# A change to a kernel

A Trainium2 kernel in Tile for eight cores. Each change is traced through the code before it is run; then its result is given, and at the end why.

## The inputs

From the reference program:

~~~python
kernel_name = 'mk_early_fusion_d1_tok_img768_r4_7822e2'
~~~

The reference program's inputs, by name, type and shape, before any split over the cores:

~~~text
x: bfloat16 [32, 3, 224, 224]
txt: bfloat16 [32, 128, 192]
L0_tok_W_lin: bfloat16 [192, 768]
L0_tok_b_lin: bfloat16 [192]
L0_tok_cls_token: bfloat16 [1, 192]
L0_attn_qkv_w: bfloat16 [3, 192, 192]
L0_attn_c_proj_w: bfloat16 [192, 192]
L0_ffn_shared_gate: bfloat16 [192, 384]
L0_ffn_shared_up: bfloat16 [192, 384]
L0_ffn_shared_down: bfloat16 [384, 192]
L0_ffn_routed_gate: bfloat16 [3, 192, 384]
L0_ffn_routed_up: bfloat16 [3, 192, 384]
L0_ffn_routed_down: bfloat16 [3, 384, 192]
L0_ffn_router_w: bfloat16 [192, 3]
L0_ffn_routing_bias: bfloat16 [3]
~~~

## The kernel

This version passes the check below.

~~~python
import numpy as np
import ml_dtypes
import concourse.bass as bass
from concourse import mybir
BF = mybir.dt.bfloat16
F32 = mybir.dt.float32
ACTF = mybir.ActivationFunctionType
ALU = mybir.AluOpType
AX = mybir.AxisListType
NIMG = 4
T = 325
H = 192
NH = 12
DH = 16
def input_shard_spec():
    ax = ("core_a", "core_b", "hbm")
    return {"x": (ax, None, None, None), "txt": (ax, None, None)}
def _tables():
    freqs = (1.0 / 1024.0) ** np.linspace(0.0, 1.0, 4, dtype=np.float32)
    t = np.arange(384, dtype=np.float32)
    th = t[:, None] * freqs[None, :]
    c, s = np.cos(th), np.sin(th)
    tab = np.stack([np.concatenate([c, c], 1), np.concatenate([s, -s], 1)], 1)
    tab = tab.reshape(3, 128, 2, 8).transpose(1, 0, 2, 3)
    tri = (np.arange(128)[None, :] >= np.arange(128)[:, None]).astype(np.float32)
    return np.ascontiguousarray(tab).astype(ml_dtypes.bfloat16), tri.astype(ml_dtypes.bfloat16), np.eye(128).astype(ml_dtypes.bfloat16)
def kernel(tc, ins, outs):
    nc = tc.nc
    out = outs[0]
    x, txt = ins["x"], ins["txt"]
    tab_np, tri_np, eye_np = _tables()
    tab_d = nc.inline_tensor(tab_np, name="ropetab")
    tri_d = nc.inline_tensor(tri_np, name="tri")
    eye_d = nc.inline_tensor(eye_np, name="eye")
    from contextlib import ExitStack
    with ExitStack() as es:
        cp = es.enter_context(tc.sbuf_pool(name="consts", bufs=1))
        wk = es.enter_context(tc.sbuf_pool(name="work", bufs=2))
        ps = es.enter_context(tc.psum_pool(name="ps", bufs=1))
        def big(name):
            return ps.tile([128, 2, 512], F32, name=name, tag="big", bufs=2)
        def small(name):
            return ps.tile([128, 512], F32, name=name, tag="sm", bufs=4)
        def smallb(name):
            return ps.tile([128, 1024], BF, name=name, tag="sm", bufs=4)
        phase = {"pre": None, "insts": []}
        def nosync(a, b, why):
            tc.add_manual_dep(a.ins, b.ins.name, mybir.DependencyInfo(mybir.DependencyClass.NoSync, mybir.DependencyReason.DATA), reason=why)
        def act_phase(set_name):
            pre = nc.scalar.preload_act_table_set(set_name)
            for i in phase["insts"]:
                nosync(pre, i, "act phase end")
            if phase["pre"] is not None:
                nosync(pre, phase["pre"], "act phase order")
            phase["pre"], phase["insts"] = pre, []
        def act(*a, **k):
            i = nc.scalar.activation(*a, **k)
            nosync(i, phase["pre"], "act phase")
            phase["insts"].append(i)
            return i
        act_phase("natural_log_exp_and_others")
        xts = []
        def load_x(n, eng):
            xt = xts[n]
            for hf in range(2):
                wid = 224 - 8 * hf
                for c in range(3):
                    src = x[n, c].rearrange("(i q) w -> q i w", q=16)[:, :, 8 * hf:224]
                    dst = xt[c * 32 + hf:c * 32 + 32:2, 16:16 + 3136].rearrange("p (i w) -> p i w", w=224)[:, :, 0:wid]
                    eng[(hf * 3 + c) % len(eng)].dma_start(out=dst, in_=src)
        eye = cp.tile([128, 128], BF, name="eye_s")
        wl = cp.tile([96, 2, 768], BF, name="wl")
        for n in range(NIMG):
            xt = cp.tile([96, 4096], BF, name=f"xt{n}")
            xts.append(xt)
            nc.gpsimd.memset(xt[:, 0:16], 0.0)
            nc.gpsimd.memset(xt[:, 3152:4096], 0.0)
        nc.scalar.dma_start(out=wl[:], in_=ins["L0_tok_W_lin"].rearrange("(a p) k -> p a k", p=96))
        nc.scalar.dma_start(out=eye[:], in_=eye_d[:, :])
        load_x(0, [nc.sync])
        addt = cp.tile([128, NIMG, 3, H], BF, name="addt")
        blin = cp.tile([128, H], BF, name="blin")
        nc.scalar.dma_start(out=blin[:], in_=ins["L0_tok_b_lin"][:].unsqueeze(0).to_broadcast([128, H]))
        qkvw = cp.tile([96, 6, H], BF, name="qkvw")
        nc.scalar.dma_start(out=qkvw[:], in_=ins["L0_attn_qkv_w"].rearrange("k (a p) d -> p (k a) d", p=96))
        nc.vector.memset(addt[:, :, 2, :], 0.0)
        nc.vector.tensor_copy(addt[:, :, 0:2, :], blin[:].unsqueeze(1).unsqueeze(1).to_broadcast([128, NIMG, 2, H]))
        for n in range(NIMG):
            nc.scalar.dma_start(out=addt[0:1, n, 0, :], in_=ins["L0_tok_cls_token"][:, :])
            nc.scalar.dma_start(out=addt[69:128, n, 1, :], in_=txt[n, 0:59, :])
            nc.scalar.dma_start(out=addt[0:69, n, 2, :], in_=txt[n, 59:128, :])
        tab = cp.tile([128, 3, 2, 8], BF, name="tab")
        nc.sync.dma_start(out=tab[:], in_=tab_d[:, :, :, :])
        load_x(1, [nc.sync])
        wp = cp.tile([96, 2, H], BF, name="wp")
        nc.sync.dma_start(out=wp[:], in_=ins["L0_attn_c_proj_w"].rearrange("(a p) f -> p a f", p=96))
        rw = cp.tile([64, 3, 3], BF, name="rw")
        nc.sync.dma_start(out=rw[:], in_=ins["L0_ffn_router_w"].rearrange("(c p) e -> p c e", p=64))
        rb = cp.tile([128, 3], BF, name="rb")
        nc.sync.dma_start(out=rb[:], in_=ins["L0_ffn_routing_bias"][:].unsqueeze(0).to_broadcast([128, 3]))
        wgu = cp.tile([128, 4, 3, 384], BF, name="wgu")
        wd = cp.tile([128, 4, 3, H], BF, name="wd")
        for e in range(4):
            g_ = ins["L0_ffn_shared_gate"][:, :] if e == 0 else ins["L0_ffn_routed_gate"][e - 1]
            u_ = ins["L0_ffn_shared_up"][:, :] if e == 0 else ins["L0_ffn_routed_up"][e - 1]
            d_ = ins["L0_ffn_shared_down"][:, :] if e == 0 else ins["L0_ffn_routed_down"][e - 1]
            nc.sync.dma_start(out=wgu[0:64, e], in_=g_.rearrange("(c p) i -> p c i", p=64))
            nc.sync.dma_start(out=wgu[64:128, e, 0:2], in_=u_[64:192].rearrange("(c p) i -> p c i", p=64))
            nc.sync.dma_start(out=wgu[64:128, e, 2], in_=u_[0:64])
            nc.sync.dma_start(out=wd[:, e], in_=d_.rearrange("(c p) o -> p c o", p=128))
        load_x(2, [nc.sync])
        load_x(3, [nc.sync])
        epsl = cp.tile([128, 1], F32, name="epsl")
        nc.vector.memset(epsl[:], 1e-5)
        epsr = cp.tile([128, 1], F32, name="epsr")
        nc.vector.memset(epsr[:], 1.1920928955078125e-07)
        qkp = []
        vau = []
        mines = []
        for b in range(3):
            t_ = cp.tile([128, 24, 32], BF, name=f"qkp{b}")
            nc.gpsimd.memset(t_[:], 0.0)
            qkp.append(t_)
        for b in range(2):
            t_ = cp.tile([128, 3, NH, 17], BF, name=f"vau{b}")
            nc.gpsimd.memset(t_[:], 1.0)
            vau.append(t_)
        for n in range(NIMG):
            t_ = cp.tile([128, 3, H], BF, name=f"mine{n}")
            nc.gpsimd.memset(t_[64:128, 2, :], 0.0)
            mines.append(t_)
        h1s = []
        for b in range(2):
            t_ = cp.tile([128, 3, H], F32, name=f"h1_{b}")
            nc.gpsimd.memset(t_[64:128, 2, :], 0.0)
            h1s.append(t_)
        wlT = cp.tile([96, 8, H], BF, name="wlT")
        for s4 in range(2):
            pt_ = smallb("wlps")
            pv = pt_[:96, 0:768].rearrange("p (s o) -> p s o", s=4)
            for s in range(4):
                for a in range(2):
                    src = wl[:, a, :].rearrange("o (q s) -> o s q", s=8)[:, s4 * 4 + s]
                    nc.tensor.transpose(pv[:, s, a * 96:(a + 1) * 96], src, eye[:96, :96])
            nc.vector.tensor_copy(wlT[:, s4 * 4:(s4 + 1) * 4, :], pv)
        wqT = cp.tile([128, 3, 288], BF, name="wqT")
        wpT = cp.tile([128, 2, H], BF, name="wpT")
        def weights2():
            pt_ = smallb("wqps")
            pq = pt_[:, 0:864].rearrange("p (c f) -> p c f", c=3)
            for c in range(3):
                for i, f in enumerate((0, 1, 4)):
                    nc.tensor.transpose(pq[0:64, c, i * 96:(i + 1) * 96], qkvw[:, f, c * 64:(c + 1) * 64], eye[:96, :96])
                cu = (c + 1) % 3
                for i, f in enumerate((2, 3, 5)):
                    nc.tensor.transpose(pq[64:128, c, i * 96:(i + 1) * 96], qkvw[:, f, cu * 64:(cu + 1) * 64], eye[:96, :96])
            nc.scalar.copy(wqT[:], pq)
        def weights3():
            pt_ = smallb("wpps")
            for b in range(2):
                for a in range(2):
                    nc.tensor.transpose(pt_[:, b * H + a * 96:b * H + a * 96 + 96], wp[:, a, 64 * b:64 * b + 128], eye[:96, :96])
            nc.vector.tensor_copy(wpT[:], pt_[:, 0:384].rearrange("p (b o) -> p b o", b=2))
            nc.vector.memset(wpT[0:64, 1, :], 0.0)
        st8 = [dict() for _ in range(NIMG)]
        def ln_stats(hsrc, nm):
            mv = wk.tile([128, 3, 2], F32, name="mv" + nm)
            for j in range(3):
                st = wk.tile([128, 6], F32, name="st" + nm, bufs=4)
                nc.vector.bn_stats(st[:], hsrc[:, j, :])
                nc.vector.bn_aggr(mv[:, j, :], st[:])
            rstd = wk.tile([128, 3], F32, name="rstd" + nm)
            act(rstd[:], mv[:, :, 1], ACTF.Ln, bias=epsl[:])
            act(rstd[:], rstd[:], ACTF.Exp, scale=-0.5)
            return mv, rstd
        def ln_T(hsrc, mv, rstd, j, xnT, nm):
            xn = wk.tile([128, 256], BF, name="xn" + nm, bufs=3)
            nc.vector.tensor_scalar(xn[:, 0:H], hsrc[:, j, :], mv[:, j, 0:1], rstd[:, j:j + 1], ALU.subtract, ALU.mult)
            nc.vector.tensor_copy(xn[:, H:256], xn[:, 0:64])
            tp = smallb("xnps")
            for c in range(3):
                nc.tensor.transpose(tp[:, c * 128:(c + 1) * 128], xn[:, c * 64:c * 64 + 128], eye[:])
            nc.any.tensor_copy(xnT[:, :, j * 128:(j + 1) * 128], tp[:, 0:384].rearrange("p (c t) -> p c t", c=3))
        def stage_a(n):
            S = st8[n]
            xt = xts[n]
            h = cp.tile([128, 3, H], BF, name=f"h{n}")
            S["h"] = h
            for j in range(2):
                hp = small("hp")
                for s in range(8):
                    lhsT = xt[:, j * 2048:(j + 1) * 2048].rearrange("p (m s) -> p s m", s=16)[:, s, :]
                    nc.tensor.matmul(hp[:, 0:H], lhsT, wlT[:, s, :], start=(s == 0), stop=(s == 7))
                nc.vector.tensor_tensor(h[:, j, :], hp[:, 0:H], addt[:, n, j, :], ALU.add)
                yield
            nc.gpsimd.tensor_copy(h[:, 2, :], addt[:, n, 2, :])
            mv, rstd = ln_stats(h, "a")
            yield
            xnT = wk.tile([128, 3, 384], BF, name="xnTa")
            qT = wk.tile([128, 3, 384], BF, name="qT")
            kT = wk.tile([128, 3, 384], BF, name="kT")
            S["qT"], S["kT"] = qT, kT
            va = vau[n % 2]
            for j in range(3):
                ln_T(h, mv, rstd, j, xnT, "a")
                yield
            for j in range(3):
                qv = big("qv")
                for c in range(3):
                    nc.tensor.matmul(qv[:, 0, 0:288], xnT[0:64, c, j * 128:(j + 1) * 128], wqT[0:64, c, :], start=(c == 0), stop=(c == 2))
                    nc.tensor.matmul(qv[:, 1, 0:288], xnT[64:128, c, j * 128:(j + 1) * 128], wqT[64:128, c, :], start=(c == 0), stop=(c == 2))
                sq = wk.tile([128, 2, H], F32, name="sq")
                act(sq[:], qv[:, :, 0:H], ACTF.Square)
                nc.any.tensor_copy(va[:, j, :, 0:16].rearrange("p (a h) d -> p a h d", a=2), qv[:, :, H:288].rearrange("p a (h d) -> p a h d", d=16))
                rs = wk.tile([128, 24], F32, name="rs", bufs=3)
                nc.vector.tensor_reduce(rs[:], sq[:].rearrange("p a (h d) -> p (a h) d", d=16), AX.X, ALU.add)
                act(rs[:], rs[:], ACTF.Ln, scale=1.0 / 16.0, bias=epsr[:])
                act(rs[:], rs[:], ACTF.Exp, scale=-0.5)
                yield
                qk = qkp[(3 * n + j) % 3]
                nc.vector.tensor_tensor(qk[:, :, 0:16].rearrange("p (a h) d -> p a h d", a=2), qv[:, :, 0:H].rearrange("p a (h d) -> p a h d", d=16), rs[:].rearrange("p (a h) -> p a h", a=2).unsqueeze(3).to_broadcast([128, 2, 12, 16]), ALU.mult)
                xv = qk[:, :, 0:16].rearrange("p h (a b) -> p h a b", a=2)
                t1 = wk.tile([128, 24, 2, 4], BF, name="t1")
                t2 = wk.tile([128, 24, 2, 4], BF, name="t2")
                cosb = tab[:, j, 0, :].rearrange("p (a b) -> p a b", a=2).unsqueeze(1).to_broadcast([128, 24, 2, 4])
                sinb = tab[:, j, 1, :].rearrange("p (a b) -> p a b", a=2).unsqueeze(1).to_broadcast([128, 24, 2, 4])
                nc.vector.tensor_tensor(t1[:], xv[:, :, :, 0:4], cosb, ALU.mult)
                nc.vector.tensor_tensor(t2[:], xv[:, :, ::-1, 0:4], sinb, ALU.mult)
                nc.vector.tensor_tensor(xv[:, :, :, 0:4], t1[:], t2[:], ALU.add)
                yield
                tp = smallb("qkT")
                for b in range(6):
                    nc.tensor.transpose(tp[:, b * 128:(b + 1) * 128], qk[:, 4 * b:4 * b + 4, :].rearrange("p h d -> p (h d)"), eye[:])
                nc.any.tensor_copy(qT[:, :, j * 128:(j + 1) * 128], tp[:, 0:384].rearrange("p (b t) -> p b t", b=3))
                nc.any.tensor_copy(kT[:, :, j * 128:(j + 1) * 128], tp[:, 384:768].rearrange("p (b t) -> p b t", b=3))
                yield
        def stage_b(n):
            S = st8[n]
            qT, kT, h, va = S["qT"], S["kT"], S["h"], vau[n % 2]
            at = wk.tile([128, 3, NH, 16], BF, name="at")
            offs = (0, 325, 522)
            for b in range(3):
                pts = []
                for pr in range(2):
                    pt = wk.tile([128, 2, 592], BF, name="pt", bufs=4)
                    pts.append(pt)
                    s0 = big("sc")
                    for q in range(2):
                        g = 2 * pr + q
                        rows = slice(32 * g, 32 * g + 32)
                        nc.tensor.matmul(s0[:, q, 0:325], kT[rows, b, 0:128], qT[rows, b, 0:325], start=True, stop=True)
                    act(pt[:, :, 0:325], s0[:, :, 0:325], ACTF.Exp, scale=0.12)
                    s1 = big("sc")
                    for q in range(2):
                        g = 2 * pr + q
                        rows = slice(32 * g, 32 * g + 32)
                        nc.tensor.matmul(s1[:, q, 0:197], kT[rows, b, 128:256], qT[rows, b, 128:325], start=True, stop=True)
                        nc.tensor.matmul(s1[:, q, 197:266], kT[rows, b, 256:384], qT[rows, b, 256:325], start=True, stop=True)
                    act(pt[:, :, 325:591], s1[:, :, 0:266], ACTF.Exp, scale=0.12)
                    for o, w in ((0, 128), (325, 128), (522, 69)):
                        nc.gpsimd.affine_select(out=pt[:, :, o:o + w], in_=pt[:, :, o:o + w], compare_op=ALU.is_ge, fill=0.0, base=0, pattern=[[0, 2], [1, w]], channel_multiplier=-1)
                    yield
                av = small("av")
                avv = av[:, 0:204].rearrange("p (j g d) -> p j g d", j=3, g=4)
                for j in range(3):
                    m = 128 if j < 2 else 69
                    for g in range(4):
                        for sb in range(j + 1):
                            o = offs[sb] + 128 * (j - sb)
                            nc.tensor.matmul(avv[0:m, j, g, :], pts[g // 2][:, g % 2, o:o + m], va[:, sb, 4 * b + g, :], start=(sb == 0), stop=(sb == j))
                rc = wk.tile([128, 3, 4], F32, name="rc")
                nc.vector.reciprocal(rc[:, 0:2], avv[:, 0:2, :, 16])
                nc.vector.reciprocal(rc[0:69, 2], avv[0:69, 2, :, 16])
                nc.vector.tensor_tensor(at[:, 0:2, 4 * b:4 * b + 4, :], avv[:, 0:2, :, 0:16], rc[:, 0:2].unsqueeze(3).to_broadcast([128, 2, 4, 16]), ALU.mult)
                nc.vector.tensor_tensor(at[0:69, 2, 4 * b:4 * b + 4, :], avv[0:69, 2, :, 0:16], rc[0:69, 2].unsqueeze(2).to_broadcast([69, 4, 16]), ALU.mult)
                yield
            h1 = h1s[n % 2]
            S["h1"] = h1
            for j in range(3):
                m = 128 if j < 2 else 69
                tp = smallb("aT")
                for k in range(2):
                    nc.tensor.transpose(tp[:, k * 128:k * 128 + m], at[0:m, j, 4 * k:4 * k + 8, :].rearrange("p h d -> p (h d)"), eye[0:m, 0:m])
                aT = wk.tile([128, 2, 128], BF, name="aT", bufs=3)
                nc.any.tensor_copy(aT[:, :, 0:m], tp[:, 0:256].rearrange("p (k t) -> p k t", k=2)[:, :, 0:m])
                cpz = small("cps")
                for k in range(2):
                    nc.tensor.matmul(cpz[0:m, 0:H], aT[:, k, 0:m], wpT[:, k, :], start=(k == 0), stop=(k == 1))
                nc.vector.tensor_tensor(h1[0:m, j, :], cpz[0:m, 0:H], h[0:m, j, :], ALU.add)
                yield
            mv, rstd = ln_stats(h1, "b")
            x2T = wk.tile([128, 3, 384], BF, name="xnTb")
            S["x2T"] = x2T
            for j in range(3):
                ln_T(h1, mv, rstd, j, x2T, "b")
                yield
            lg = small("lg")
            for j in range(3):
                for c in range(3):
                    nc.tensor.matmul(lg[:, 3 * j:3 * j + 3], x2T[0:64, c, j * 128:(j + 1) * 128], rw[:, c, :], start=(c == 0), stop=(c == 2))
            pr_ = wk.tile([128, 3, 3], F32, name="prob")
            nc.vector.tensor_tensor(pr_[:], lg[:, 0:9].rearrange("p (j e) -> p j e", e=3), rb[:].unsqueeze(1).to_broadcast([128, 3, 3]), ALU.add)
            act(pr_[:], pr_[:], ACTF.Exp, scale=-1.0)
            nc.vector.tensor_scalar(pr_[:], pr_[:], 1.0, None, ALU.add)
            nc.vector.reciprocal(pr_[:], pr_[:])
            yield
            cm = wk.tile([128, 3, 3], F32, name="cm")
            nc.vector.tensor_tensor(cm[:, :, 0:2], pr_[:, :, 0:2], pr_[:, :, 1:3], ALU.is_lt)
            nc.vector.tensor_tensor(cm[:, :, 2], pr_[:, :, 0], pr_[:, :, 2], ALU.is_lt)
            d0 = wk.tile([128, 3, 3], F32, name="d0")
            nc.vector.tensor_tensor(d0[:, :, 0], cm[:, :, 0], cm[:, :, 2], ALU.mult)
            nc.vector.scalar_tensor_tensor(d0[:, :, 1], cm[:, :, 0], 0.0, cm[:, :, 1], ALU.is_equal, ALU.mult)
            nc.vector.tensor_tensor(d0[:, :, 2], d0[:, :, 0], d0[:, :, 1], ALU.add)
            nc.vector.tensor_scalar(d0[:, :, 2], d0[:, :, 2], -1.0, 1.0, ALU.mult, ALU.add)
            keep = wk.tile([128, 3, 3], F32, name="keep")
            nc.vector.scalar_tensor_tensor(keep[:], d0[:], 0.0, pr_[:], ALU.is_equal, ALU.mult)
            tot = wk.tile([128, 3], F32, name="tot")
            nc.vector.tensor_reduce(tot[:], keep[:], AX.X, ALU.add)
            nc.vector.reciprocal(tot[:], tot[:])
            wrt = wk.tile([128, 3, 3], BF, name="wrt")
            nc.vector.tensor_tensor(wrt[:], keep[:], tot[:].unsqueeze(2).to_broadcast([128, 3, 3]), ALU.mult)
            wB = wk.tile([128, 3, 384], BF, name="wB")
            S["wB"] = wB
            yield
            for e in range(3):
                wps = small("wps")
                for j in range(3):
                    nc.tensor.matmul(wps[:, j * 128:(j + 1) * 128], wrt[:, j, e:e + 1].to_broadcast([128, 128]), eye[:], start=True, stop=True)
                nc.any.tensor_copy(wB[:, e, :], wps[:, 0:384])
                yield
        def stage_g(n):
            S = st8[n]
            x2T, wB = S["x2T"], S["wB"]
            hT = wk.tile([128, 12, 325], BF, name="hT")
            S["hT"] = hT
            for e in range(4):
                for it in range(3):
                    gu = big("gu")
                    for c in range(3):
                        nc.tensor.matmul(gu[:, 0, 0:325], wgu[0:64, e, c, it * 128:(it + 1) * 128], x2T[0:64, c, 0:325], start=(c == 0), stop=(c == 2))
                        nc.tensor.matmul(gu[:, 1, 0:325], wgu[64:128, e, c, it * 128:(it + 1) * 128], x2T[64:128, c, 0:325], start=(c == 0), stop=(c == 2))
                    sg = wk.tile([128, 325], BF, name="sg", bufs=4)
                    act(sg[:], gu[:, 0, 0:325], ACTF.Silu)
                    if e > 0:
                        sw = wk.tile([128, 325], BF, name="sw", bufs=4)
                        nc.gpsimd.tensor_tensor(sw[:], sg[:], wB[:, e - 1, 0:325], ALU.mult)
                        sg = sw
                    nc.vector.tensor_tensor(hT[:, 3 * e + it, :], sg[:], gu[:, 1, 0:325], ALU.mult)
                    yield
        def stage_d(n):
            S = st8[n]
            hT, h1, mine = S["hT"], S["h1"], mines[n]
            for j in range(3):
                m = 128 if j < 2 else 69
                dp = small("dp")
                for k in range(12):
                    nc.tensor.matmul(dp[0:m, 0:H], hT[:, k, j * 128:j * 128 + m], wd[:, k // 3, k % 3, :], start=(k == 0), stop=(k == 11))
                nc.vector.tensor_tensor(mine[0:m, j, :], dp[0:m, 0:H], h1[0:m, j, :], ALU.add)
                yield
            every = cp.tile([128, 8, 576], BF, name=f"every{n}")
            with tc.collective(replica_groups=[list(range(8))], shared_outs=[every[:]], sems=1) as cc:
                (recv,) = cc.sems
                cc.remote_dma_broadcast_einops(every[:], mine[:].rearrange("p j o -> p (j o)"), remote_sem=recv, repeat="R p f -> S p R f")
                cc.wait_inc(recv, 16, acquire=[every[:]])
            ov = out.rearrange("(r i) t o -> i t r o", i=NIMG)[n]
            for j in range(3):
                m = 128 if j < 2 else 69
                nc.sync.dma_start(out=ov[j * 128:j * 128 + m], in_=every[0:m, :, j * H:(j + 1) * H])
            yield
        def merge(*gens):
            import itertools
            steps = [(g, c) for g, c in gens]
            done = [0] * len(steps)
            live = set(range(len(steps)))
            while live:
                i = min(live, key=lambda k: ((done[k] + 0.5) / steps[k][1], k))
                try:
                    next(steps[i][0])
                    done[i] += 1
                except StopIteration:
                    live.discard(i)
        ga = stage_a(0)
        for _ in range(2):
            next(ga)
        weights2()
        weights3()
        merge((ga, 14))
        for n in range(NIMG):
            w = [(stage_b(n), 20)]
            if n > 0:
                w.append((stage_d(n - 1), 4))
            if n + 1 < NIMG:
                w.append((stage_a(n + 1), 16))
            merge(*w)
            act_phase("silu_and_others")
            merge((stage_g(n), 12))
            act_phase("natural_log_exp_and_others")
        merge((stage_d(NIMG - 1), 4))
~~~

## The check

Each version is built for the chip and then run in the instruction-level simulator with its race detector on. The run must end, and the outputs must be finite and agree with the reference within bounds. A version can fail by a data race, a semaphore race, a deadlock, NaN or inf, wrong values, a read of memory that it has not written, or a refusal by the build. The simulator fills memory that was never written with NaN and refuses most reads of bytes that still belong to an earlier tile. Tile gives a tile its slot at its first write; tiles of one tag take their slots in the order in which the code first writes them, while other ready work may be reordered; a deadlock over slots is found when the kernel is built.

## Change 1, to the kernel above

~~~diff
--- before.py
+++ after.py
@@ -38,11 +38,11 @@
         wk = es.enter_context(tc.sbuf_pool(name="work", bufs=2))
         ps = es.enter_context(tc.psum_pool(name="ps", bufs=1))
         def big(name):
-            return ps.tile([128, 2, 512], F32, name=name, tag="big", bufs=2)
+            return ps.tile([128, 2, 512], F32, name=name, tag="big", bufs=3)
         def small(name):
-            return ps.tile([128, 512], F32, name=name, tag="sm", bufs=4)
+            return ps.tile([128, 512], F32, name=name, tag="sm", bufs=2)
         def smallb(name):
-            return ps.tile([128, 1024], BF, name=name, tag="sm", bufs=4)
+            return ps.tile([128, 1024], BF, name=name, tag="sm", bufs=2)
         phase = {"pre": None, "insts": []}
         def nosync(a, b, why):
             tc.add_manual_dep(a.ins, b.ins.name, mybir.DependencyInfo(mybir.DependencyClass.NoSync, mybir.DependencyReason.DATA), reason=why)
@@ -74,26 +74,27 @@
             xt = cp.tile([96, 4096], BF, name=f"xt{n}")
             xts.append(xt)
             nc.gpsimd.memset(xt[:, 0:16], 0.0)
-            nc.gpsimd.memset(xt[:, 3152:4096], 0.0)
+            (nc.vector if n == 0 else nc.gpsimd).memset(xt[:, 3152:4096], 0.0)
         nc.scalar.dma_start(out=wl[:], in_=ins["L0_tok_W_lin"].rearrange("(a p) k -> p a k", p=96))
         nc.scalar.dma_start(out=eye[:], in_=eye_d[:, :])
-        load_x(0, [nc.sync])
+        load_x(0, [nc.sync, nc.sync, nc.scalar])
         addt = cp.tile([128, NIMG, 3, H], BF, name="addt")
         blin = cp.tile([128, H], BF, name="blin")
+        qkvw = cp.tile([96, 6, H], BF, name="qkvw")
         nc.scalar.dma_start(out=blin[:], in_=ins["L0_tok_b_lin"][:].unsqueeze(0).to_broadcast([128, H]))
-        qkvw = cp.tile([96, 6, H], BF, name="qkvw")
         nc.scalar.dma_start(out=qkvw[:], in_=ins["L0_attn_qkv_w"].rearrange("k (a p) d -> p (k a) d", p=96))
         nc.vector.memset(addt[:, :, 2, :], 0.0)
-        nc.vector.tensor_copy(addt[:, :, 0:2, :], blin[:].unsqueeze(1).unsqueeze(1).to_broadcast([128, NIMG, 2, H]))
-        for n in range(NIMG):
-            nc.scalar.dma_start(out=addt[0:1, n, 0, :], in_=ins["L0_tok_cls_token"][:, :])
-            nc.scalar.dma_start(out=addt[69:128, n, 1, :], in_=txt[n, 0:59, :])
-            nc.scalar.dma_start(out=addt[0:69, n, 2, :], in_=txt[n, 59:128, :])
+        nc.vector.tensor_copy(addt[:, 0, 0:2, :], blin[:].unsqueeze(1).to_broadcast([128, 2, H]))
+        nc.vector.tensor_copy(addt[:, 1:NIMG, 0:2, :], blin[:].unsqueeze(1).unsqueeze(1).to_broadcast([128, NIMG - 1, 2, H]))
+        nc.sync.dma_start(out=addt[0:1, :, 0, :], in_=ins["L0_tok_cls_token"][:, :].unsqueeze(1).to_broadcast([1, NIMG, H]))
+        nc.sync.dma_start(out=addt[69:128, :, 1, :], in_=txt[:, 0:59, :].rearrange("n t o -> t n o"))
+        nc.sync.dma_start(out=addt[0:69, :, 2, :], in_=txt[:, 59:128, :].rearrange("n t o -> t n o"))
         tab = cp.tile([128, 3, 2, 8], BF, name="tab")
-        nc.sync.dma_start(out=tab[:], in_=tab_d[:, :, :, :])
+        nc.scalar.dma_start(out=tab[:], in_=tab_d[:, :, :, :])
         load_x(1, [nc.sync])
         wp = cp.tile([96, 2, H], BF, name="wp")
-        nc.sync.dma_start(out=wp[:], in_=ins["L0_attn_c_proj_w"].rearrange("(a p) f -> p a f", p=96))
+        nc.scalar.dma_start(out=wp[:], in_=ins["L0_attn_c_proj_w"].rearrange("(a p) f -> p a f", p=96))
+        load_x(2, [nc.sync])
         rw = cp.tile([64, 3, 3], BF, name="rw")
         nc.sync.dma_start(out=rw[:], in_=ins["L0_ffn_router_w"].rearrange("(c p) e -> p c e", p=64))
         rb = cp.tile([128, 3], BF, name="rb")
@@ -103,17 +104,20 @@
         for e in range(4):
             g_ = ins["L0_ffn_shared_gate"][:, :] if e == 0 else ins["L0_ffn_routed_gate"][e - 1]
             u_ = ins["L0_ffn_shared_up"][:, :] if e == 0 else ins["L0_ffn_routed_up"][e - 1]
-            d_ = ins["L0_ffn_shared_down"][:, :] if e == 0 else ins["L0_ffn_routed_down"][e - 1]
             nc.sync.dma_start(out=wgu[0:64, e], in_=g_.rearrange("(c p) i -> p c i", p=64))
             nc.sync.dma_start(out=wgu[64:128, e, 0:2], in_=u_[64:192].rearrange("(c p) i -> p c i", p=64))
             nc.sync.dma_start(out=wgu[64:128, e, 2], in_=u_[0:64])
-            nc.sync.dma_start(out=wd[:, e], in_=d_.rearrange("(c p) o -> p c o", p=128))
-        load_x(2, [nc.sync])
+        nc.sync.dma_start(out=wd[:, 0], in_=ins["L0_ffn_shared_down"].rearrange("(c p) o -> p c o", p=128))
+        nc.sync.dma_start(out=wd[:, 1:4], in_=ins["L0_ffn_routed_down"].rearrange("e (c p) o -> p e c o", p=128))
         load_x(3, [nc.sync])
         epsl = cp.tile([128, 1], F32, name="epsl")
         nc.vector.memset(epsl[:], 1e-5)
         epsr = cp.tile([128, 1], F32, name="epsr")
         nc.vector.memset(epsr[:], 1.1920928955078125e-07)
+        cmh = cp.tile([128, 3], F32, name="cmh")
+        nc.vector.memset(cmh[:], -0.5)
+        cexp = cp.tile([128, 9], F32, name="cexp")
+        nc.vector.memset(cexp[:], 2.718281828459045)
         qkp = []
         vau = []
         mines = []
@@ -121,7 +125,7 @@
             t_ = cp.tile([128, 24, 32], BF, name=f"qkp{b}")
             nc.gpsimd.memset(t_[:], 0.0)
             qkp.append(t_)
-        for b in range(2):
+        for b in range(NIMG):
             t_ = cp.tile([128, 3, NH, 17], BF, name=f"vau{b}")
             nc.gpsimd.memset(t_[:], 1.0)
             vau.append(t_)
@@ -130,7 +134,7 @@
             nc.gpsimd.memset(t_[64:128, 2, :], 0.0)
             mines.append(t_)
         h1s = []
-        for b in range(2):
+        for b in range(NIMG):
             t_ = cp.tile([128, 3, H], F32, name=f"h1_{b}")
             nc.gpsimd.memset(t_[64:128, 2, :], 0.0)
             h1s.append(t_)
@@ -170,8 +174,12 @@
                 nc.vector.bn_stats(st[:], hsrc[:, j, :])
                 nc.vector.bn_aggr(mv[:, j, :], st[:])
             rstd = wk.tile([128, 3], F32, name="rstd" + nm)
-            act(rstd[:], mv[:, :, 1], ACTF.Ln, bias=epsl[:])
-            act(rstd[:], rstd[:], ACTF.Exp, scale=-0.5)
+            if nm == "a":
+                act(rstd[:], mv[:, :, 1], ACTF.Ln, bias=epsl[:])
+                act(rstd[:], rstd[:], ACTF.Exp, scale=-0.5)
+            else:
+                nc.gpsimd.tensor_scalar(rstd[:], mv[:, :, 1], 1e-5, None, ALU.add)
+                nc.gpsimd.tensor_tensor(rstd[:], rstd[:], cmh[:], ALU.pow)
             return mv, rstd
         def ln_T(hsrc, mv, rstd, j, xnT, nm):
             xn = wk.tile([128, 256], BF, name="xn" + nm, bufs=3)
@@ -196,11 +204,11 @@
             nc.gpsimd.tensor_copy(h[:, 2, :], addt[:, n, 2, :])
             mv, rstd = ln_stats(h, "a")
             yield
-            xnT = wk.tile([128, 3, 384], BF, name="xnTa")
-            qT = wk.tile([128, 3, 384], BF, name="qT")
-            kT = wk.tile([128, 3, 384], BF, name="kT")
+            xnT = wk.tile([128, 3, 384], BF, name="xnTa", bufs=3)
+            qT = wk.tile([128, 3, 384], BF, name="qT", bufs=3)
+            kT = wk.tile([128, 3, 384], BF, name="kT", bufs=3)
             S["qT"], S["kT"] = qT, kT
-            va = vau[n % 2]
+            va = vau[n]
             for j in range(3):
                 ln_T(h, mv, rstd, j, xnT, "a")
                 yield
@@ -210,7 +218,7 @@
                     nc.tensor.matmul(qv[:, 0, 0:288], xnT[0:64, c, j * 128:(j + 1) * 128], wqT[0:64, c, :], start=(c == 0), stop=(c == 2))
                     nc.tensor.matmul(qv[:, 1, 0:288], xnT[64:128, c, j * 128:(j + 1) * 128], wqT[64:128, c, :], start=(c == 0), stop=(c == 2))
                 sq = wk.tile([128, 2, H], F32, name="sq")
-                act(sq[:], qv[:, :, 0:H], ACTF.Square)
+                nc.scalar.activation(sq[:], qv[:, :, 0:H], ACTF.Square)
                 nc.any.tensor_copy(va[:, j, :, 0:16].rearrange("p (a h) d -> p a h d", a=2), qv[:, :, H:288].rearrange("p a (h d) -> p a h d", d=16))
                 rs = wk.tile([128, 24], F32, name="rs", bufs=3)
                 nc.vector.tensor_reduce(rs[:], sq[:].rearrange("p a (h d) -> p (a h) d", d=16), AX.X, ALU.add)
@@ -236,8 +244,8 @@
                 yield
         def stage_b(n):
             S = st8[n]
-            qT, kT, h, va = S["qT"], S["kT"], S["h"], vau[n % 2]
-            at = wk.tile([128, 3, NH, 16], BF, name="at")
+            qT, kT, h, va = S["qT"], S["kT"], S["h"], vau[n]
+            at = wk.tile([128, 3, NH, 16], BF, name="at", bufs=3)
             offs = (0, 325, 522)
             for b in range(3):
                 pts = []
@@ -274,7 +282,11 @@
                 nc.vector.tensor_tensor(at[:, 0:2, 4 * b:4 * b + 4, :], avv[:, 0:2, :, 0:16], rc[:, 0:2].unsqueeze(3).to_broadcast([128, 2, 4, 16]), ALU.mult)
                 nc.vector.tensor_tensor(at[0:69, 2, 4 * b:4 * b + 4, :], avv[0:69, 2, :, 0:16], rc[0:69, 2].unsqueeze(2).to_broadcast([69, 4, 16]), ALU.mult)
                 yield
-            h1 = h1s[n % 2]
+            S["at"] = at
+        def stage_t(n):
+            S = st8[n]
+            at, h = S["at"], S["h"]
+            h1 = h1s[n]
             S["h1"] = h1
             for j in range(3):
                 m = 128 if j < 2 else 69
@@ -289,7 +301,7 @@
                 nc.vector.tensor_tensor(h1[0:m, j, :], cpz[0:m, 0:H], h[0:m, j, :], ALU.add)
                 yield
             mv, rstd = ln_stats(h1, "b")
-            x2T = wk.tile([128, 3, 384], BF, name="xnTb")
+            x2T = wk.tile([128, 3, 384], BF, name="xnTb", bufs=3)
             S["x2T"] = x2T
             for j in range(3):
                 ln_T(h1, mv, rstd, j, x2T, "b")
@@ -299,8 +311,8 @@
                 for c in range(3):
                     nc.tensor.matmul(lg[:, 3 * j:3 * j + 3], x2T[0:64, c, j * 128:(j + 1) * 128], rw[:, c, :], start=(c == 0), stop=(c == 2))
             pr_ = wk.tile([128, 3, 3], F32, name="prob")
-            nc.vector.tensor_tensor(pr_[:], lg[:, 0:9].rearrange("p (j e) -> p j e", e=3), rb[:].unsqueeze(1).to_broadcast([128, 3, 3]), ALU.add)
-            act(pr_[:], pr_[:], ACTF.Exp, scale=-1.0)
+            nc.vector.scalar_tensor_tensor(pr_[:], lg[:, 0:9].rearrange("p (j e) -> p j e", e=3), -1.0, rb[:].unsqueeze(1).to_broadcast([128, 3, 3]), ALU.mult, ALU.subtract)
+            nc.gpsimd.tensor_tensor(pr_[:].rearrange("p j e -> p (j e)"), cexp[:], pr_[:].rearrange("p j e -> p (j e)"), ALU.pow)
             nc.vector.tensor_scalar(pr_[:], pr_[:], 1.0, None, ALU.add)
             nc.vector.reciprocal(pr_[:], pr_[:])
             yield
@@ -319,7 +331,7 @@
             nc.vector.reciprocal(tot[:], tot[:])
             wrt = wk.tile([128, 3, 3], BF, name="wrt")
             nc.vector.tensor_tensor(wrt[:], keep[:], tot[:].unsqueeze(2).to_broadcast([128, 3, 3]), ALU.mult)
-            wB = wk.tile([128, 3, 384], BF, name="wB")
+            wB = wk.tile([128, 3, 384], BF, name="wB", bufs=3)
             S["wB"] = wB
             yield
             for e in range(3):
@@ -330,8 +342,8 @@
                 yield
         def stage_g(n):
             S = st8[n]
-            x2T, wB = S["x2T"], S["wB"]
-            hT = wk.tile([128, 12, 325], BF, name="hT")
+            x2T = S["x2T"]
+            hT = wk.tile([128, 12, 325], BF, name="hT", bufs=3)
             S["hT"] = hT
             for e in range(4):
                 for it in range(3):
@@ -341,11 +353,12 @@
                         nc.tensor.matmul(gu[:, 1, 0:325], wgu[64:128, e, c, it * 128:(it + 1) * 128], x2T[64:128, c, 0:325], start=(c == 0), stop=(c == 2))
                     sg = wk.tile([128, 325], BF, name="sg", bufs=4)
                     act(sg[:], gu[:, 0, 0:325], ACTF.Silu)
-                    if e > 0:
-                        sw = wk.tile([128, 325], BF, name="sw", bufs=4)
-                        nc.gpsimd.tensor_tensor(sw[:], sg[:], wB[:, e - 1, 0:325], ALU.mult)
-                        sg = sw
-                    nc.vector.tensor_tensor(hT[:, 3 * e + it, :], sg[:], gu[:, 1, 0:325], ALU.mult)
+                    if e == 0:
+                        nc.vector.tensor_tensor(hT[:, it, :], sg[:], gu[:, 1, 0:325], ALU.mult)
+                    else:
+                        sw = wk.tile([128, 325], BF, name="sw", bufs=6)
+                        nc.vector.tensor_tensor(sw[:], sg[:], gu[:, 1, 0:325], ALU.mult)
+                        nc.gpsimd.tensor_tensor(hT[:, 3 * e + it, :], sw[:], S["wB"][:, e - 1, 0:325], ALU.mult)
                     yield
         def stage_d(n):
             S = st8[n]
@@ -384,15 +397,26 @@
             next(ga)
         weights2()
         weights3()
-        merge((ga, 14))
-        for n in range(NIMG):
-            w = [(stage_b(n), 20)]
-            if n > 0:
-                w.append((stage_d(n - 1), 4))
-            if n + 1 < NIMG:
-                w.append((stage_a(n + 1), 16))
+        merge((ga, 14), (stage_a(1), 16))
+        for p in range(2):
+            n0, n1 = 2 * p, 2 * p + 1
+            w = [(stage_b(n0), 9)]
+            if p == 0:
+                w.append((stage_a(2), 24))
+            else:
+                w.append((stage_a(3), 12))
+                w.append((stage_d(0), 4))
+            merge(*w)
+            w = [(stage_b(n1), 9), (stage_t(n0), 10)]
+            if p == 1:
+                w.append((stage_d(1), 6))
             merge(*w)
             act_phase("silu_and_others")
-            merge((stage_g(n), 12))
-            act_phase("natural_log_exp_and_others")
-        merge((stage_d(NIMG - 1), 4))
+            merge((stage_g(n0), 12), (stage_t(n1), 8))
+            w = [(stage_g(n1), 12)]
+            if p == 1:
+                w.append((stage_d(2), 8))
+            merge(*w)
+            if p == 0:
+                act_phase("natural_log_exp_and_others")
+        merge((stage_d(3), 4))
~~~

### Trace

1. The diff, hunk by hunk.
- PSUM tags: `big` goes from 2 to 3 slots, `sm` from 4 to 2.
- Loads: one `xt0` memset moves to VectorE. The `addt`, `tab` and `wp` DMAs are regrouped or moved between queues. `wd` is loaded by two DMAs.
- New constants `cmh` [128,3] and `cexp` [128,9]. `vau` and `h1` grow from 2 to 4 tiles each.
- `ln_stats("b")` and the router's exponential use `ALU.pow` on GpSimd. `Square` leaves the phase list.
- SBUF work tags `xnTa`, `qT`, `kT`, `at`, `xnTb`, `wB` and `hT` go from 2 to 3 slots, `sw` from 4 to 6.
- `stage_b` is split into `stage_b` and `stage_t`. The gate product order in `stage_g` changes.
- The driver merges `stage_a(0)` with `stage_a(1)` and handles the images in pairs.

2. PSUM space. A `big` tile is 2*512*4 = 4096 bytes, two banks, so three take 6 banks. An `sm` tile is 2048 bytes, so two take 2 banks. The total is 8 of 8, which fits.

3. Can two `sm` slots deadlock? Each `hp`, `tp`, `av`, `cpz`, `lg`, `wps` and `dp` is written and drained within one generator step. In `stage_t`, `tp` is copied to `aT` before `cpz` is written. The only `big` tile held over a yield is `qv`. During the first merge at most one is pending per image, two of three slots. With `(stage_b(2), 9)` and `(stage_a(3), 12)`, at most one `stage_b` step falls between a `qv` and its reader, and its `sc` tiles are drained by `Exp` in that step. No cycle is visible.

4. Input DMAs. The class token becomes [1,1,H] broadcast to [1,4,H], matching `addt[0:1, :, 0, :]`. `txt[:, 0:59, :]` rearranged to t n o gives [59,4,192] for rows 69:128. The two `tensor_copy` calls that together cover `addt[:, :, 0:2, :]` precede these writes in code, and Tile tracks the write-after-write. `wd[:, 1:4]` receives [128,3,3,192] from "p e c o", the same layout as before. All closed.

5. Router arithmetic. `scalar_tensor_tensor` computes (lg * -1) - rb = -(lg + rb), and e raised to that is the old `Exp` with scale -1. `rstd` is (var + 1e-5)^-0.5. The GpSimd operands are all in SBUF: `pr_`, `cexp`, `mv`, `rstd`, `cmh`. Since GpSimd has no PSUM port, it matters that `lg` is read by VectorE, and it is. The Trainium skill does not say whether GpSimd implements `pow`, so that remains a residual doubt.

6. `stage_g` and names. `S["wB"]` is set in `stage_t(n0)`, merged to completion before `stage_g(n0)`. `stage_t(1)` completes beside `stage_g(0)` before `stage_g(1)`. `sw` is a product read from PSUM by VectorE. GpSimd then reads only `sw` and `wB`. `hT(3)` reuses the slot of `hT(0)`, whose last reader `stage_d(0)` is emitted earlier. `at(3)` and `x2T(3)` likewise follow `stage_t(0)` and `stage_g(0)`. Closed.

7. `qk = qkp[(3 * n + j) % 3]` equals `qkp[j]` for every n. Do the merged `stage_a(0)` and `stage_a(1)` overlap on it? `stage_a` has 15 steps: two for `hp`, one for statistics, three `ln_T`, then qv / qk / transpose per j. `ga` has run two, so its step s has key (s-2.5)/14. For `stage_a(1)` the key is (s-0.5)/16.
- j=0: ga writes at 5.5/14 = 0.393 and transposes at 6.5/14 = 0.464. Image 1 writes at 7.5/16 = 0.469. This is safe.
- j=1: ga writes at 8.5/14 = 0.607 and transposes at 9.5/14 = 0.679. Image 1 writes at 10.5/16 = 0.656, between them.
- j=2: ga writes at 0.821 and transposes at 0.893. Image 1 writes at 13.5/16 = 0.844, also between.
Tile orders accesses as traced, so there is no race. Image 0's transposes then read image 1's q and k for tokens 128 onward. That is a values fault. How far it moves the output depends on weights not printed.

8. SBUF space, since many tags grew. The `consts` pool per partition, in bytes: eye 256, wl 3072, xt 4*8192 = 32768, addt 4608, blin 384, qkvw 2304, tab 96, wp 768, rw and rb 24, wgu 9216, wd 4608, epsl/epsr/cmh/cexp 56, qkp 4608, vau 4*1224 = 4896, mine 4608, h1 4*2304 = 9216, wlT 3072, wqT 1728, wpT 768, h 4608, every 4*9216 = 36864. The sum is 128528.

9. The `work` pool: mv, st and rstd 336, xn 3072, xnTa+qT+kT 3*6912 = 20736, sq 3072, rs 288, t1 and t2 1536, at 3456, pt 4*2368 = 9472, rc 96, aT 1536, xnTb 6912, the small router tiles 348, wB 6912, hT 3*7800 = 23400, sg 2600, sw 3900. The sum is 87672.

10. Together 128528 + 87672 = 216200 bytes before any padding. The Trainium skill's SBUF page gives 224 KiB active minus a 16 KiB descriptor scratch, about 208 KiB, which is 212992 bytes. The total is 3208 bytes above it. Do lifetimes help? Each `consts` name has its own slot with `bufs=1`, and both pools stay open through the `ExitStack`, so nothing is shared. The old kernel summed to about 187 KB and fitted. The added third slots (5*2304 + 1152 + 7800), `sw` (1300), `vau` (2448) and `h1` (4608) carry it over.

11. Weighing. Two faults stand. The SBUF total exceeds the usable space, and that is met at the build, before any instruction runs. It depends on the 16 KiB scratch being reserved here, and no printed line changes that. If the space were granted, the overwritten `qkp[1]` and `qkp[2]` would give wrong values for image 0 on every schedule. The forecast is a build refusal for lack of space, with wrong values as the next most likely result.

Verdict before the run: the build refuses it (chance of passing: 7 in 100).

### Result

The version was refused by the build.

~~~text
ValueError: Not enough space for pool "work" with 86.34375 kb per partition, max_allocated=0 in MemoryType.SB. There was 82.09375 kb per partition left
Pool allocated at kernel.py:46
~~~

## Trying a fix

Step 10 found this: "work" needs 86.34375 kb and 82.09375 kb is left, 4.25 kb short. A third `hT` slot holds nothing live, since `stage_d(0)` and `stage_d(1)` precede `stage_g(2)`. Two slots suffice. Step 7's `qkp` overlap also needs separate tiles for alternate images.

~~~diff
--- before.py
+++ after.py
@@ -122,5 +122,5 @@
         vau = []
         mines = []
-        for b in range(3):
+        for b in range(4):
             t_ = cp.tile([128, 24, 32], BF, name=f"qkp{b}")
             nc.gpsimd.memset(t_[:], 0.0)
@@ -226,5 +226,5 @@
                 act(rs[:], rs[:], ACTF.Exp, scale=-0.5)
                 yield
-                qk = qkp[(3 * n + j) % 3]
+                qk = qkp[2 * (n % 2) + j % 2]
                 nc.vector.tensor_tensor(qk[:, :, 0:16].rearrange("p (a h) d -> p a h d", a=2), qv[:, :, 0:H].rearrange("p a (h d) -> p a h d", d=16), rs[:].rearrange("p (a h) -> p a h", a=2).unsqueeze(3).to_broadcast([128, 2, 12, 16]), ALU.mult)
                 xv = qk[:, :, 0:16].rearrange("p h (a b) -> p h a b", a=2)
@@ -344,5 +344,5 @@
             S = st8[n]
             x2T = S["x2T"]
-            hT = wk.tile([128, 12, 325], BF, name="hT", bufs=3)
+            hT = wk.tile([128, 12, 325], BF, name="hT", bufs=2)
             S["hT"] = hT
             for e in range(4):
~~~

Dropping one `hT` slot frees about 7.6 kb; the fourth `qkp` tile takes 1.5 kb. The "work" pool then asks for about 78.7 kb of 80.6 kb. Images 0 and 1 hold disjoint `qkp` pairs, and each image transposes a tile before reusing it. The remaining risks are `ALU.pow` on GpSimd and the unphased `Square`. Both look smaller than the space fault was. Chance of passing: 82 in 100.

The patched version passed the check.

The run confirms that the patched kernel fits and gives right values; it was not run on a chip. The patch cures the fault for the check and keeps the rest of the change. It gives up the third `hT` slot, so the first write of `hT(2)` must wait for the last read in `stage_d(0)`, and each image now rotates over two `qkp` tiles. No run tested the `qkp` hunk alone.

## Why change 1 failed

The deciding rule is the build's: pools open together must fit side by side in one partition. It agrees with the SBUF page of the Trainium skill, about 208 KiB. Before the change the same tags summed to 187324 bytes unpadded, which left room.

The second rule is that Tile orders accesses as traced, so a tile rewritten before its reader is traced gives that reader the new data. Earlier, only one `stage_a` was merged at a time.

On a chip. The build refuses this version, so no program exists and nothing reaches a chip.

The trace in hindsight. The forecast was right, and steps 8 to 10 decided it. Their unpadded sums, 128528 and 87672, recount correctly. Rounding each slot up to 32 bytes adds 240 and 744. Another 160 bytes that no printed tile explains widen the excess from 3208 to 4352.

Step 10 rested on the 16 KiB scratch being reserved, and the message agrees with that to within those 160 bytes. Step 5's doubt about GpSimd `pow` is settled for build and simulator, because the patched version leaves those lines untouched and passes.

Step 7's second fault recounts correctly. The patched version does not have it, since `2 * (n % 2) + j % 2` gives images 0 and 1 separate `qkp` tiles. The wrong values themselves were not run.

Step 6 rightly placed `hT(3)` in the slot of `hT(0)` for three slots. With the patch's two slots, `hT(2)` follows `hT(0)` and `hT(3)` follows `hT(1)`, whose last readers are also emitted earlier.

To carry over. When a change adds `bufs` and persistent tiles to pools that are open together, add up every tag of both pools in bytes, rounded per slot to 32, against about 208 KiB per partition. When it also interleaves two images, check that tiles indexed modulo a small count differ between them, or that each image's last read of a shared tile is traced before the other image's write.
